# A change to a kernel

A Trainium2 kernel in Tile for eight cores. Each change is traced through the code before it is run; then its result is given, and at the end why.

## The inputs

From the reference program:

~~~python
kernel_name = 'mk_decoder_postln_d1_seqx_r8_0e14db'
~~~

The reference program's inputs, by name, type and shape, before any split over the cores:

~~~text
x: bfloat16 [32, 56, 128]
ctx_1024: bfloat16 [32, 1500, 128]
L0_attn_w_attn: bfloat16 [128, 384]
L0_attn_b_attn: bfloat16 [384]
L0_attn_w_proj: bfloat16 [128, 128]
L0_attn_b_proj: bfloat16 [128]
L0_xattn_wq: bfloat16 [128, 128]
L0_xattn_wk: bfloat16 [128, 128]
L0_xattn_wv: bfloat16 [128, 128]
L0_xattn_wo: bfloat16 [128, 128]
L0_xattn_rel_bias: bfloat16 [32, 16]
L0_ffn_w1_w: bfloat16 [512, 128]
L0_ffn_w1_s: bfloat16 [512]
L0_ffn_w2_w: bfloat16 [512, 128]
L0_ffn_w2_s: bfloat16 [512]
L0_ffn_h1_w: bfloat16 [512, 512]
L0_ffn_h1_s: bfloat16 [512]
L0_ffn_h2_w: bfloat16 [512, 512]
L0_ffn_h2_s: bfloat16 [512]
L0_ffn_w3_w: bfloat16 [128, 512]
L0_ffn_w3_s: bfloat16 [128]
~~~

## The kernel

This version passes the check below.

~~~python
import ml_dtypes
import numpy as np
import concourse.bass as bass
from concourse import mybir
BF = mybir.dt.bfloat16
F32 = mybir.dt.float32
I32 = mybir.dt.int32
ET = mybir.EngineType
ACTF = mybir.ActivationFunctionType
ALU = mybir.AluOpType
AX = mybir.AxisListType
NB, T, D, S, H = 4, 56, 128, 1500, 16
NT, P = 12, 125
EPS = 1e-5
CORES = ("core_a", "core_b", "hbm")
def input_shard_spec():
    spec = {
        "x": (CORES, None, None),
        "ctx_1024": (CORES, None, None),
    }
    for n in ("w1", "w2", "h1", "h2", "w3"):
        spec[f"L0_ffn_{n}_w"] = (CORES, None)
        spec[f"L0_ffn_{n}_s"] = (CORES,)
    return spec
def _bucket(rp):
    b = 16 if rp > 0 else 0
    a = abs(rp)
    if a < 8:
        return b + a
    return b + 7 + sum(a >= lim for lim in (8, 12, 16, 23, 32, 46, 64, 91))
def _consts():
    c = np.zeros((128, 362), np.float32)
    c[:, 0:128] = np.eye(128)
    for t in range(112):
        for s in range(112):
            if t // 56 != s // 56 or s > t:
                c[t, 128 + s] = -1e12
    for p in range(128):
        c[p, 240 + (p % 64) // 8] = 1.0
        c[p, 248 + (p // 8) % 2] = 1.0
    for k in range(56):
        c[k, 250 + 56 + k] = 1.0
    o = np.zeros((32, 305), np.float32)
    for k in range(305):
        o[_bucket(k - 55), k] = 1.0
    return c.astype(ml_dtypes.bfloat16), o.astype(ml_dtypes.bfloat16)
def _toep(td, j):
    a = td[:, :]
    return bass.AP(tensor=a.tensor, offset=a.offset + P * j, ap=[[1, P], [305, 16], [1, 56]])
def kernel(tc, ins, outs):
    nc = tc.nc
    c1, c2 = _consts()
    cblob = nc.inline_tensor(c1, name="kconsts")
    oblob = nc.inline_tensor(c2, name="konehot")
    with (
        tc.sbuf_pool(name="cst", bufs=1) as cp,
        tc.sbuf_pool(name="wk", bufs=3) as wp,
        tc.manual_schedule(engines={ET.PE, ET.Activation, ET.DVE}),
    ):
        _body(tc, ins, outs, cp, wp, cblob, oblob)
def _body(tc, ins, outs, cp, wp, cblob, oblob):
    nc = tc.nc
    pe, act, dve, pool, sp = nc.tensor, nc.scalar, nc.vector, nc.gpsimd, nc.sync
    x, ctx = ins["x"], ins["ctx_1024"]
    out = outs[0]
    def sb(shape, name, dt=BF):
        return cp.tile(shape, dt, name=name)
    def load(eng, shape, src, name, dt=BF):
        t = cp.tile(shape, dt, name=name)
        eng.dma_start(out=t[:], in_=src)
        return t
    xn = load(sp, [112, 2, 128], x[:, :, :].rearrange("(j i) t c -> (i t) j c", j=2), "xn")
    cst = load(act, [128, 362], cblob[:, :], "cst")
    brow = load(act, [1, 384], ins["L0_attn_b_attn"][:].unsqueeze(0), "brow")
    rel = sb([32, 2, 16], "rel")
    rtab = ins["L0_xattn_rel_bias"]
    batt = load(pool, [128, 1], ins["L0_attn_b_attn"][256:384].unsqueeze(1), "batt")
    wat = load(sp, [128, 384], ins["L0_attn_w_attn"][:, :], "wat")
    wpj = load(act, [128, 128], ins["L0_attn_w_proj"][:, :], "wpj")
    act.preload_act_table_set("natural_log_exp_and_others")
    bprj = load(pool, [1, 128], ins["L0_attn_b_proj"][:].unsqueeze(0), "bprj")
    pool.dma_start(out=rel[:, 0, :], in_=rtab[:, :])
    pool.dma_start(out=rel[:, 1, :], in_=rtab[31:32, :].to_broadcast([32, 16]))
    ident = cst[:, 0:128]
    id112 = cst[0:112, 0:112]
    mask = cst[0:112, 128:240]
    m8 = cst[:, 240:248]
    mpar = cst[:, 248:250]
    shid = cst[0:56, 250:362]
    ctxn = [sb([P, NT, 128], f"ctxn{b}") for b in range(NB)]
    ctxT = [sb([128, NT * P + 4], f"ctxT{b}") for b in range(NB)]
    kT = [sb([128, NT * P + 4], f"kT{b}") for b in range(NB)]
    vaug = [sb([128, NT, 8, 17], f"vaug{b}") for b in range(NB)]
    qbd = [sb([128, 8, 56], f"qbd{b}") for b in range(NB)]
    def load_ctx(b):
        sp.dma_start(out=ctxn[b][:, 0:2, :], in_=ctx[b, 0:250, :].rearrange("(j p) c -> p j c", p=P))
        sp.dma_start(out=ctxn[b][:, 2:12, :], in_=ctx[b, 250:1500, :].rearrange("(p j) c -> p j c", p=P))
    relx = sb([32, 16], "relx")
    tabr = sb([16, 305], "tabr")
    load_ctx(0)
    wkx = load(sp, [128, 128], ins["L0_xattn_wk"][:, :], "wkx")
    wqx = load(sp, [128, 128], ins["L0_xattn_wq"][:, :], "wqx")
    load_ctx(1)
    wvx = load(sp, [128, 128], ins["L0_xattn_wv"][:, :], "wvx")
    oneh = load(act, [32, 305], oblob[:, :], "oneh")
    w1n = load(sp, [64, 128], ins["L0_ffn_w1_w"][:, :], "w1n")
    w2n = load(sp, [64, 128], ins["L0_ffn_w2_w"][:, :], "w2n")
    h1n = load(sp, [64, 512], ins["L0_ffn_h1_w"][:, :], "h1n")
    h2n = load(sp, [64, 512], ins["L0_ffn_h2_w"][:, :], "h2n")
    w3n = load(sp, [16, 512], ins["L0_ffn_w3_w"][:, :], "w3n")
    load_ctx(2)
    won = load(sp, [128, 128], ins["L0_xattn_wo"][:, :], "won")
    load_ctx(3)
    scl = sb([64, 5], "scl")
    for k, nm in enumerate(("w1", "w2", "h1", "h2", "w3")):
        n = 16 if nm == "w3" else 64
        pool.dma_start(out=scl[0:n, k : k + 1], in_=ins[f"L0_ffn_{nm}_s"][:].unsqueeze(1))
    eps = sb([128, 1], "eps", F32)
    warm = sb([128, 128], "warm")
    dve.memset(warm[:], 0.0)
    dve.memset(eps[:], EPS)
    ones1 = sb([1, 112], "ones1")
    dve.memset(ones1[:], 1.0)
    pool.tensor_tensor(rel[:, 0, :], rel[:, 0, :], rel[:, 1, :], ALU.subtract)
    NW = 30
    wts = [sb([P, H, 64], f"wt{i}") for i in range(NW)]
    for b in range(NB):
        pool.memset(ctxT[b][:, NT * P :], 0.0)
        pool.memset(kT[b][:, NT * P :], 0.0)
    for b in range(NB):
        pool.memset(vaug[b][:, :, :, 16:17], 1.0)
    for i in range(NW):
        pool.memset(wts[i][:, :, 56:64], 1.0)
    sclf = sb([64, 5], "sclf", F32)
    pool.tensor_copy(sclf[:, 0:4], scl[:, 0:4])
    pool.tensor_copy(sclf[0:16, 4:5], scl[0:16, 4:5])
    for k, w in enumerate((w1n, w2n, h1n, h2n, w3n)):
        n = 16 if k == 4 else 64
        pool.tensor_scalar(w[:], w[:], sclf[0:n, k : k + 1], 1.0, ALU.mult, ALU.mult)
    wom = sb([128, 2, 128], "wom")
    mparf = sb([128, 2], "mparf", F32)
    pool.tensor_copy(mparf[:], mpar)
    for par in range(2):
        pool.tensor_scalar(wom[:, par, :], won[:], mparf[:, par : par + 1], 1.0, ALU.mult, ALU.mult)
    def wt(shape, name, dt=F32):
        return wp.tile(shape, dt, name=name, tag=name)
    def newton(var, n):
        v, y, a = wt([112, 1], "nv")[0:n], wt([112, 1], "ny")[0:n], wt([112, 1], "na")[0:n]
        dve.tensor_scalar(v, var, EPS, None, ALU.add)
        dve.tensor_scalar(y.bitcast(I32), v.bitcast(I32), -0.5, float(0x5F3759DF), ALU.mult, ALU.add)
        for _ in range(2):
            dve.tensor_tensor(a, y, y, ALU.mult)
            dve.scalar_tensor_tensor(a, a, -0.5, v, ALU.mult, ALU.mult)
            dve.scalar_tensor_tensor(y, a, 1.5, y, ALU.add, ALU.mult)
        return y
    def newton_pool(var, n, mean):
        v, y, a = wt([112, 1], "pv_")[0:n], wt([112, 1], "py_")[0:n], wt([112, 1], "pa_")[0:n]
        pool.tensor_scalar(v, var, EPS, 1.0, ALU.add, ALU.mult)
        pool.tensor_scalar(y.bitcast(I32), v.bitcast(I32), -0.5, float(0x5F3759DF), ALU.mult, ALU.add)
        for _ in range(2):
            pool.tensor_tensor(a, y, y, ALU.mult)
            pool.tensor_tensor(a, a, v, ALU.mult)
            pool.tensor_scalar(a, a, -0.5, 1.5, ALU.mult, ALU.add)
            pool.tensor_tensor(y, y, a, ALU.mult)
        return y
    def ln_act(var, n):
        r = wt([112, 1], "lr")[0:n]
        act.activation(r, var, ACTF.Ln, bias=eps[0:n, :])
        act.activation(r, r, ACTF.Exp, scale=-0.5)
        return r
    def stats(src, n):
        st, mv = wt([112, 6], "st"), wt([112, 2], "mv")
        dve.bn_stats(st[0:n], src)
        dve.bn_aggr(mv[0:n], st[0:n])
        return mv
    chp = tc.psum_pool(name="ch", bufs=4)
    flp = tc.psum_pool(name="fl", bufs=4)
    ch_pool, fl_pool = chp.__enter__(), flp.__enter__()
    def ch(shape, dt=F32):
        return ch_pool.tile(shape, dt, name="ch", tag="ch")
    def fl(shape, dt=F32):
        return fl_pool.tile(shape, dt, name="fl", tag="fl")
    x1 = sb([112, 2, 128], "x1")
    x1T = sb([128, 2, 112], "x1T")
    xT = sb([128, 2, 112], "xT")
    rsd = 1.0 / float(np.sqrt(np.float32(128)))
    xb = sb([112, 2, 128], "xb", F32)
    vp = sb([112, 2, 128], "vp")
    wvp = sb([128, 128], "wvp")
    wvT = sb([128, 128], "wvT")
    bvb = sb([128, 112], "bvb")
    eb = sb([P, 2, H, 56], "eb")
    qTs = [sb([128, 112], f"qTs{j}") for j in range(2)]
    kTs = [sb([128, 112], f"kTs{j}") for j in range(2)]
    def x_transpose(j):
        tp = ch([128, 112], BF)
        pe.transpose(tp[:], xn[:, j, :], id112)
        dve.tensor_copy(xT[:, j, :], tp[:])
    def attn_qk(j, mk, on_act):
        ps = []
        for k in range(2):
            ps.append(mk([128, 112]))
            pe.matmul(ps[k][:], lhsT=brow[0:1, k * 128 : k * 128 + 128], rhs=ones1[:], start=True, stop=False)
            pe.matmul(ps[k][:], lhsT=wat[:, k * 128 : k * 128 + 128], rhs=xT[:, j, :], start=False, stop=True)
        dve.tensor_scalar(qTs[j][:], ps[0][:], rsd, None, ALU.mult)
        (act.copy if on_act else dve.tensor_copy)(kTs[j][:], ps[1][:])
    nm = [sb([112, 1], f"nm{j}", F32) for j in range(2)]
    sm = [sb([112, 1], f"sm{j}", F32) for j in range(2)]
    rs = [sb([112, 1], f"rs{j}", F32) for j in range(2)]
    pex = [sb([112, 112], f"pex{j}") for j in range(2)]
    yv = [sb([112, 128], f"yv{j}", F32) for j in range(2)]
    def attn_soft(j, mk):
        sps = mk([112, 112])
        pe.matmul(sps[:], lhsT=id112, rhs=mask, start=True, stop=False)
        pe.matmul(sps[:], lhsT=qTs[j][:], rhs=kTs[j][:], start=False, stop=True)
        dve.tensor_reduce(nm[j][:], sps[:], AX.X, ALU.max, negate=True)
        return sps
    def attn_exp(j, sps):
        act.activation(pex[j][:], sps[:], ACTF.Exp, bias=nm[j][:], accum_out=sm[j][:])
    def attn_pT(j, mk):
        tp = mk([112, 112], BF)
        pe.transpose(tp[:], pex[j][:], id112)
        dve.reciprocal(rs[j][:], sm[j][:])
        pT = sb([112, 112], f"pT{j}")
        dve.tensor_copy(pT[:], tp[:])
        return pT
    def attn_av_mm(j, mk, pT):
        ps = mk([112, 128])
        pe.matmul(ps[:], lhsT=pT[:], rhs=vp[:, j, :], start=True, stop=True)
        return ps
    def attn_av_dve(j, ps):
        dve.scalar_tensor_tensor(yv[j][:], ps[:], rs[j][:], xb[:, j, :], ALU.mult, ALU.add)
        return stats(yv[j][:], 112)
    def attn_x1(j, mk, mv, r):
        dve.tensor_scalar(x1[:, j, :], yv[j][:], mv[:, 0:1], r, ALU.subtract, ALU.mult)
        tp = mk([128, 112], BF)
        pe.transpose(tp[:], x1[:, j, :], id112)
        dve.tensor_copy(x1T[:, j, :], tp[:])
    def ctx_tr(mk, b, r, e, n=4):
        tp = mk([128, 8, 128], BF)
        for i in range(n):
            pe.transpose(tp[:, i, 0:P], ctxn[b][:, r * 4 + i, :], ident[0:P, 0:P])
        e(ctxT[b][:, r * 4 * P : (r * 4 + n) * P].rearrange("p (i s) -> p i s", s=P), tp[:, 0:n, 0:P])
    def k_proj(mk, b, r, e):
        ps = mk([128, 512])
        pe.matmul(ps[:, 0:500], lhsT=wkx[:], rhs=ctxT[b][:, r * 500 : r * 500 + 500], start=True, stop=True)
        e(kT[b][:, r * 500 : r * 500 + 500], ps[:, 0:500])
    def v_proj(mk, b, r):
        ps = mk([128, 4, 128])
        for i in range(4):
            o = (r * 4 + i) * P
            pe.matmul(ps[:, i, :], lhsT=ctxT[b][:, o : o + 128], rhs=wvx[:], start=True, stop=True)
        dve.tensor_copy(vaug[b][:, r * 4 : r * 4 + 4, :, 0:16], ps[:].rearrange("p i (w e) -> p i w e", e=16))
    def q_proj(mk, b):
        ps = mk([128, 56])
        pe.matmul(ps[:], lhsT=wqx[:], rhs=x1T[:, b // 2, (b % 2) * 56 : (b % 2) * 56 + 56], start=True, stop=True)
        dve.tensor_tensor(
            qbd[b][:],
            ps[:].unsqueeze(1).to_broadcast([128, 8, 56]),
            m8.unsqueeze(2).to_broadcast([128, 8, 56]),
            ALU.mult,
        )
    wps = fl([128, 128])
    def warmup(n):
        for _ in range(n):
            pe.matmul(wps[:], lhsT=warm[:], rhs=warm[:], start=True, stop=True)
    warmup(25)
    x_transpose(0)
    dve.tensor_copy(bvb[:], batt[:].to_broadcast([128, 112]))
    warmup(3)
    attn_qk(0, ch, True)
    x_transpose(1)
    tp = fl([128, 128], BF)
    pe.transpose(tp[:], wat[:, 256:384], ident)
    act.copy(wvT[:], tp[:])
    warmup(3)
    sps = attn_soft(0, ch)
    ps = fl([128, 128])
    pe.matmul(ps[:], lhsT=wvT[:], rhs=wpj[:], start=True, stop=True)
    act.copy(wvp[:], ps[:])
    attn_exp(0, sps)
    ctx_tr(fl, 0, 2, dve.tensor_copy)
    ps = fl([112, 2, 128])
    for j in range(2):
        pe.matmul(ps[:, j, :], lhsT=xT[:, j, :], rhs=wvp[:], start=True, stop=True)
    act.copy(vp[:], ps[:])
    xp = ch([112, 2, 128])
    def xbias(j):
        pe.matmul(xp[:, j, :], lhsT=id112, rhs=xn[:, j, :], start=True, stop=False)
        pe.matmul(xp[:, j, :], lhsT=bvb[:], rhs=wpj[:], start=False, stop=False)
        pe.matmul(xp[:, j, :], lhsT=ones1[:], rhs=bprj[:], start=False, stop=True)
    xbias(0)
    pT = attn_pT(0, ch)
    xbias(1)
    act.copy(xb[:], xp[:])
    ctx_tr(fl, 0, 0, act.copy)
    ps_av = attn_av_mm(0, ch, pT)
    ctx_tr(fl, 0, 1, act.copy)
    mv = attn_av_dve(0, ps_av)
    r = ln_act(mv[:, 1:2], 112)
    k_proj(fl, 0, 0, act.copy)
    k_proj(fl, 0, 1, act.copy)
    act.activation(relx[:], rel[:, 0, :], ACTF.Exp)
    act.preload_act_table_set("exp_and_others")
    ctx_tr(fl, 1, 2, dve.tensor_copy)
    attn_x1(0, ch, mv, r)
    ctx_tr(fl, 1, 0, dve.tensor_copy)
    warmup(4)
    q_proj(ch, 0)
    ctx_tr(fl, 1, 1, dve.tensor_copy)
    k_proj(fl, 0, 2, dve.tensor_copy)
    warmup(9)
    flp.__exit__(None, None, None)
    chp.__exit__(None, None, None)
    mspm = tc.psum_pool(name="ms", bufs=2, reuse_waits="tile")
    scpm = tc.psum_pool(name="sc", bufs=3, reuse_waits="tile")
    msp, scp = mspm.__enter__(), scpm.__enter__()
    def ms(shape, dt=F32):
        return msp.tile(shape, dt, name="ms", tag="ms")
    wmine = sb([128, 704], "wmine")
    wall = sb([128, 11, 8, 64], "wall")
    def ffn_weights():
        tp = ms([128, 704], BF)
        pe.transpose(tp[:, 0:64], w1n[:], ident[0:64, 0:64])
        pe.transpose(tp[:, 64:128], w2n[:], ident[0:64, 0:64])
        for q, w in enumerate((h1n, h2n)):
            for k in range(4):
                o = 128 + q * 256 + k * 64
                pe.transpose(tp[:, o : o + 64], w[:, k * 128 : k * 128 + 128], ident[0:64, 0:64])
        for k in range(4):
            o = 640 + k * 16
            pe.transpose(tp[:, o : o + 16], w3n[:, k * 128 : k * 128 + 128], ident[0:16, 0:16])
        dve.tensor_copy(wmine[:], tp[:])
        with tc.collective(replica_groups=[list(range(8))], shared_outs=[wall[:]], sems=1) as cc:
            cc.remote_dma_broadcast_einops(
                wall[:],
                wmine[:].rearrange("p (k f) -> p k f", f=64),
                remote_sem=cc.sems[0],
                repeat="R p k f -> S p k R f",
            )
            cc.wait_inc(cc.sems[0], 16, acquire=[wall[:]])
    def W12(k, m):
        return wall[:, k, 2 * m : 2 * m + 2, :].rearrange("p r f -> p (r f)")
    def HW(q, k, m):
        return wall[:, 2 + q * 4 + k, 2 * m : 2 * m + 2, :].rearrange("p r f -> p (r f)")
    def W3(k):
        return wall[:, 10, :, k * 16 : k * 16 + 16]
    aT = sb([128, 2, 2, 56], "aT")
    aTu = sb([128, 2, 2, 56], "aTu")
    x2U = [sb([112, 128], "x2U0"), sb([56, 128], "x2U1"), sb([56, 128], "x2U2")]
    x2T = [sb([128, 112], "x2T0"), sb([128, 56], "x2T1"), sb([128, 56], "x2T2")]
    recs = sb([128, NB, 8], "recs", F32)
    pvt = {}
    def fin_norm(b):
        o = pvt.pop(b)
        an = sb([128, 8, 16], f"an{b}")
        dve.reciprocal(recs[:, b, :], o[:, :, 16])
        dve.tensor_tensor(an[:], o[:, :, 0:16], recs[:, b, :].unsqueeze(2).to_broadcast([128, 8, 16]), ALU.mult)
        return an
    def fin_tr(b, mk, an):
        tp = mk([128, 2, 64], BF)
        pe.transpose(tp[:].rearrange("p q t -> p (q t)"), an[:].rearrange("p w d -> p (w d)"), ident)
        dst = aTu[:, :, b, :] if b < 2 else aT[:, b - 2, :, :]
        dve.tensor_copy(dst, tp[:, :, 0:56])
    def finish(b, mk):
        fin_tr(b, mk, fin_norm(b))
    def unit_mm(u, mk):
        n = 112 if u == 0 else 56
        y2 = mk([n, 128])
        pe.matmul(
            y2[:],
            lhsT=id112 if u == 0 else ident[0:112, 56 * (u - 1) : 56 * (u - 1) + 56],
            rhs=x1[:, 0 if u == 0 else 1, :],
            start=True,
            stop=False,
        )
        for par in range(2):
            lhsT = aTu[:, par].rearrange("p b t -> p (b t)") if u == 0 else aT[:, u - 1, par, :]
            pe.matmul(y2[:], lhsT=lhsT, rhs=wom[:, par, :], start=False, stop=(par == 1))
        return y2
    def unit_tr(u, mk):
        n = 112 if u == 0 else 56
        tp = mk([128, n], BF)
        pe.transpose(tp[:], x2U[u][:], ident[0:n, 0:n])
        dve.tensor_copy(x2T[u][:], tp[:])
    ustate = {}
    def unit_a(u):
        n = 112 if u == 0 else 56
        y2 = unit_mm(u, ms)
        y2s = sb([n, 128], f"y2s{u}", F32)
        dve.tensor_copy(y2s[:], y2[:])
        mv = stats(y2s[:], n)
        ustate[u] = (y2s, mv, newton_pool(mv[0:n, 1:2], n, None))
    def unit_a1():
        y2 = unit_mm(1, ms)
        y2s = sb([56, 128], "y2s1", F32)
        dve.tensor_copy(y2s[:], y2[:])
        mv = stats(y2s[:], 56)
        ustate[1] = (y2s, mv, newton(mv[0:56, 1:2], 56))
    def unit_x(u):
        n = 112 if u == 0 else 56
        y2s, mv, r = ustate[u]
        dve.tensor_scalar(x2U[u][:], y2s[:], mv[0:n, 0:1], r, ALU.subtract, ALU.mult)
    hA1 = sb([128, 4, 112], "hA1")
    def early_w12(p):
        ps = ms([128, 2, 2, 112])
        for k in range(2):
            for m in range(2):
                pe.matmul(ps[:, k, m, :], lhsT=W12(k, 2 * p + m), rhs=x2T[0][:], start=True, stop=True)
        e = wt([128, 2, 112], "e")
        act.activation(e[:], ps[:, 0], ACTF.Tanh, scale=0.5)
        dve.scalar_tensor_tensor(e[:], e[:], 1.0, ps[:, 0], ALU.add, ALU.mult)
        dve.scalar_tensor_tensor(hA1[:, 2 * p : 2 * p + 2, :], e[:], 0.5, ps[:, 1], ALU.mult, ALU.mult)
    def scores(g, keep):
        b, i = divmod(g, NT)
        ps = [scp.tile([128, 2, 512], F32, name="sc", tag="sc") for _ in range(2)]
        for _ in range(keep):
            pe.matmul(ps[0][:, 0, 0:448], lhsT=ident, rhs=ctxT[0][:, 0:448], start=True, stop=True)
        for k in range(2):
            o = (i + k) * P
            for q in range(2):
                pe.matmul(
                    ps[k][:, q, 0:448],
                    lhsT=kT[b][64 * q : 64 * q + 64, o : o + 128],
                    rhs=qbd[b][64 * q : 64 * q + 64].rearrange("p h t -> p (h t)"),
                    start=True,
                    stop=True,
                )
        for k in range(2):
            act.activation(
                wts[(g + k) % NW][:, :, 0:56].rearrange("p (q h) t -> p q h t", q=2),
                ps[k][0:P, :, 0:448].rearrange("p q (h t) -> p q h t", t=56),
                ACTF.Exp,
            )
    def ebm(b, i):
        w = wts[(b * NT + i) % NW]
        pool.tensor_tensor(w[:, :, 0:56], w[:, :, 0:56], eb[:, i, :, ::-1], ALU.mult)
    def pv(g):
        b, i = divmod(g, NT)
        if i == 2:
            pvt[b] = ms([128, 8, 17])
        w = wts[g % NW]
        for k in range(8):
            pe.matmul(
                pvt[b][:, k, :],
                lhsT=w[:, 2 * k : 2 * k + 2, :].rearrange("p h t -> p (h t)"),
                rhs=vaug[b][0:P, i, k, :],
                start=(i == 2 and k == 0),
                stop=(i == (11 if b == 3 else 1)),
                skip_group_check=True,
            )
    st = {}
    def tab():
        tbp = ms([16, 305])
        pe.matmul(tbp[:], lhsT=relx[:], rhs=oneh[:], start=True, stop=True)
        dve.tensor_copy(tabr[:], tbp[:])
        td = nc.dram_tensor("toep", [16, 305], BF)
        sp.dma_start(out=td[:, :], in_=tabr[:])
        for j in range(2):
            sp.dma_start(out=eb[:, j], in_=_toep(td, j))
    def X2():
        attn_qk(1, ms, False)
    def X3():
        st["s"] = attn_soft(1, ms)
        attn_exp(1, st["s"])
    def X5():
        st["pT"] = attn_pT(1, ms)
    def X6():
        st["mv"] = attn_av_dve(1, attn_av_mm(1, ms, st["pT"]))
        st["r"] = newton_pool(st["mv"][:, 1:2], 112, None)
    def X7():
        attn_x1(1, ms, st["mv"], st["r"])
    def PVs(b, a, c):
        return [lambda g=b * NT + i: pv(g) for i in range(a, c)]
    def Tj(b):
        return [lambda: ctx_tr(ms, b, 0, dve.tensor_copy, 8), lambda: ctx_tr(ms, b, 2, dve.tensor_copy)]
    def Kj(b):
        return [lambda r=r: k_proj(ms, b, r, dve.tensor_copy) for r in range(3)]
    def Vj(b):
        return [lambda r=r: v_proj(ms, b, r) for r in range(3)]
    Qj = [lambda b=b: q_proj(ms, b) for b in range(NB)]
    EB = [[lambda b=b, i=i: ebm(b, i) for i in range(2)] for b in range(NB)]
    FN = [lambda b=b: st.__setitem__(("an", b), fin_norm(b)) for b in range(NB)]
    FT = [lambda b=b: fin_tr(b, ms, st[("an", b)]) for b in range(NB)]
    T1, T2, T3 = Tj(1), Tj(2), Tj(3)
    K1, K2, K3 = Kj(1), Kj(2), Kj(3)
    V0, V1, V2, V3 = Vj(0), Vj(1), Vj(2), Vj(3)
    def PVo(b, *ii):
        return [lambda g=b * NT + i, f=(b, i): pv(g) for i in ii]
    plan = [
        [K1[0], tab],
        [K1[1], X2],
        [K1[2], X3],
        [Qj[1], X5, V0[0]],
        [X6, V0[1], ffn_weights],
        [V0[2], T2[1]],
        [T2[0]] + PVo(0, 2, 3) + EB[0],
        [K2[0]] + PVo(0, 4, 5, 6),
        [K2[1]] + PVo(0, 7, 8, 9) + [X7],
        [K2[2]] + PVo(0, 10, 11, 0, 1),
        [FN[0], Qj[2], FT[0], V1[0]] + EB[1],
        [V1[1], T3[0], T3[1], V1[2]],
        [K3[0]] + PVo(1, 2, 3, 4),
        [K3[1]] + PVo(1, 5, 6, 7) + EB[2],
        [K3[2]] + PVo(1, 8, 9, 10),
        [V2[0]] + PVo(1, 11, 0, 1),
        [FN[1], Qj[3], FT[1], V2[1]],
        [lambda: unit_a(0), V2[2], V3[0]],
        [V3[1]] + PVo(2, 2, 3, 4, 5),
        [lambda: unit_x(0)] + PVo(2, 6, 7, 8, 9) + EB[3] + [lambda: unit_tr(0, ms), V3[2]],
        PVo(2, 10, 11, 0, 1) + [FN[2]],
        PVo(3, 2, 3, 4, 5),
        [FT[2]] + PVo(3, 6, 7) + [lambda: unit_a1()],
        PVo(3, 8, 9, 0, 1, 10) + [lambda: early_w12(1)],
    ]
    before = {21: lambda: early_w12(0)}
    for k, jobs in enumerate(plan):
        if k in before:
            before[k]()
        scores(2 * k, 1 if 0 < k < 5 else 0)
        for f in jobs:
            f()
    act.preload_act_table_set("gelu_and_others")
    unit_x(1)
    hB1 = sb([128, 4, 112], "hB1")
    hC = [sb([128, 4, 112], "hC0"), sb([128, 4, 56], "hC1"), sb([128, 4, 56], "hC2")]
    def hid(mk, q, src, n, ms_=range(4), ps=None):
        ps = ps if ps is not None else mk([128, 4, n])
        for m in ms_:
            for k in range(4):
                pe.matmul(ps[:, m, :], lhsT=HW(q, k, m), rhs=src[:, k, :], start=(k == 0), stop=(k == 3))
        return ps
    for f in PVo(3, 11):
        f()
    an3 = fin_norm(3)
    scpm.__exit__(None, None, None)
    mspm.__exit__(None, None, None)
    tlp = tc.psum_pool(name="tl", bufs=8, reuse_waits="tile")
    tl_pool = tlp.__enter__()
    def tl(shape, dt=F32):
        return tl_pool.tile(shape, dt, name="tl", tag="tl")
    def w12(u):
        uv = [tl([128, 4, 56]) for _ in range(2)]
        for k in range(2):
            for m in range(4):
                pe.matmul(uv[k][:, m, :], lhsT=W12(k, m), rhs=x2T[u][:], start=True, stop=True)
        th = sb([128, 4, 56], f"th{u}", F32)
        act.activation(th[:], uv[0][:], ACTF.Tanh, scale=0.5)
        return uv, th
    def silu(u, uv, th):
        h = sb([128, 4, 56], f"hA_{u}")
        dve.scalar_tensor_tensor(th[:], th[:], 1.0, uv[0][:], ALU.add, ALU.mult)
        dve.scalar_tensor_tensor(h[:], th[:], 0.5, uv[1][:], ALU.mult, ALU.mult)
        return h
    def gelu(src, n, name):
        h = sb([128, 4, n], name)
        act.activation(h[:], src[:], ACTF.Gelu)
        return h
    def w3_out(u):
        n = 112 if u == 0 else 56
        y3 = tl([n, 128])
        pe.matmul(y3[:], lhsT=ident[0:n, 0:n], rhs=x2U[u][:], start=True, stop=False)
        for k in range(4):
            pe.matmul(y3[:], lhsT=hC[u][:, k, :], rhs=W3(k), start=False, stop=(k == 3))
        return y3
    def ln3_pool(u, y3):
        n = 112 if u == 0 else 56
        y3s = sb([n, 128], f"y3s{u}", F32)
        dve.tensor_copy(y3s[:], y3[:])
        mv = stats(y3s[:], n)
        return y3s, mv, newton_pool(mv[0:n, 1:2], n, None)
    fin = [sb([112, 128], "fin0"), sb([56, 128], "fin1"), sb([56, 128], "fin2")]
    every = [sb([112, 8, 128], "every0"), sb([56, 8, 128], "every1"), sb([56, 8, 128], "every2")]
    outv = out[:, :, :].rearrange("(r q) t c -> q t r c", q=4)
    outv2 = out[:, :, :].rearrange("(r j i) t c -> j (i t) r c", j=2, i=2)
    unit_tr(1, tl)
    fin_tr(3, tl, an3)
    uv1, th1 = w12(1)
    y2 = unit_mm(2, tl)
    ps = hid(tl, 0, hA1, 112)
    act.activation(hB1[:], ps[:], ACTF.Gelu)
    mv2 = stats(y2[:], 56)
    hA_1 = silu(1, uv1, th1)
    r2 = newton(mv2[0:56, 1:2], 56)
    dve.tensor_scalar(x2U[2][:], y2[:], mv2[0:56, 0:1], r2, ALU.subtract, ALU.mult)
    ps = hid(tl, 0, hA_1, 56)
    hB_1 = gelu(ps, 56, "hB_1")
    ps = hid(tl, 1, hB1, 112)
    act.activation(hC[0][:], ps[:], ACTF.Gelu)
    unit_tr(2, tl)
    ps = hid(tl, 1, hB_1, 56)
    act.activation(hC[1][:], ps[:], ACTF.Gelu)
    uv2, th2 = w12(2)
    hA_2 = silu(2, uv2, th2)
    y3 = w3_out(0)
    l0 = ln3_pool(0, y3)
    ps = hid(tl, 0, hA_2, 56)
    hB_2 = gelu(ps, 56, "hB_2")
    y31 = w3_out(1)
    mv1 = stats(y31[:], 56)
    ps = hid(tl, 1, hB_2, 56)
    act.activation(hC[2][:], ps[:], ACTF.Gelu)
    act.preload_act_table_set("natural_log_exp_and_others")
    r1 = ln_act(mv1[0:56, 1:2], 56)
    with tc.collective(replica_groups=[list(range(8))], shared_outs=[e[:] for e in every], sems=3) as cc:
        def send(u, y, mv, r, dst):
            n = 112 if u == 0 else 56
            dve.tensor_scalar(fin[u][:], y[:], mv[0:n, 0:1], r, ALU.subtract, ALU.mult)
            cc.remote_dma_broadcast_einops(every[u][:], fin[u][:], remote_sem=cc.sems[u], repeat="R p f -> S p R f")
            cc.wait_inc(cc.sems[u], 16, acquire=[every[u][:]])
            sp.dma_start(out=dst, in_=every[u][:])
        send(0, *l0, outv2[0])
        send(1, y31, mv1, r1, outv[2])
        y3 = w3_out(2)
        mv = stats(y3[:], 56)
        r = ln_act(mv[0:56, 1:2], 56)
        send(2, y3, mv, r, outv[3])
    tlp.__exit__(None, None, None)
~~~

## The check

Each version is built for the chip and then run in the instruction-level simulator with its race detector on. The run must end, and the outputs must be finite and agree with the reference within bounds. A version can fail by a data race, a semaphore race, a deadlock, NaN or inf, wrong values, a read of memory that it has not written, or a refusal by the build. The simulator fills memory that was never written with NaN and refuses most reads of bytes that still belong to an earlier tile. Tile gives a tile its slot at its first write; tiles of one tag take their slots in the order in which the code first writes them, while other ready work may be reordered; a deadlock over slots is found when the kernel is built.

## Change 1, to the kernel above

~~~diff
--- before.py
+++ after.py
@@ -197,13 +197,16 @@
         pe.transpose(tp[:], xn[:, j, :], id112)
         dve.tensor_copy(xT[:, j, :], tp[:])
     def attn_qk(j, mk, on_act):
-        ps = []
+        if on_act:
+            ps = [mk([128, 112])[:] for _ in range(2)]
+        else:
+            p2 = mk([128, 2, 112])
+            ps = [p2[:, 0, :], p2[:, 1, :]]
         for k in range(2):
-            ps.append(mk([128, 112]))
-            pe.matmul(ps[k][:], lhsT=brow[0:1, k * 128 : k * 128 + 128], rhs=ones1[:], start=True, stop=False)
-            pe.matmul(ps[k][:], lhsT=wat[:, k * 128 : k * 128 + 128], rhs=xT[:, j, :], start=False, stop=True)
-        dve.tensor_scalar(qTs[j][:], ps[0][:], rsd, None, ALU.mult)
-        (act.copy if on_act else dve.tensor_copy)(kTs[j][:], ps[1][:])
+            pe.matmul(ps[k], lhsT=brow[0:1, k * 128 : k * 128 + 128], rhs=ones1[:], start=True, stop=False)
+            pe.matmul(ps[k], lhsT=wat[:, k * 128 : k * 128 + 128], rhs=xT[:, j, :], start=False, stop=True)
+        dve.tensor_scalar(qTs[j][:], ps[0], rsd, None, ALU.mult)
+        (act.copy if on_act else dve.tensor_copy)(kTs[j][:], ps[1])
     nm = [sb([112, 1], f"nm{j}", F32) for j in range(2)]
     sm = [sb([112, 1], f"sm{j}", F32) for j in range(2)]
     rs = [sb([112, 1], f"rs{j}", F32) for j in range(2)]
@@ -309,7 +312,7 @@
     q_proj(ch, 0)
     ctx_tr(fl, 1, 1, dve.tensor_copy)
     k_proj(fl, 0, 2, dve.tensor_copy)
-    warmup(9)
+    warmup(5)
     flp.__exit__(None, None, None)
     chp.__exit__(None, None, None)
     mspm = tc.psum_pool(name="ms", bufs=2, reuse_waits="tile")
@@ -409,8 +412,11 @@
                 pe.matmul(ps[:, k, m, :], lhsT=W12(k, 2 * p + m), rhs=x2T[0][:], start=True, stop=True)
         e = wt([128, 2, 112], "e")
         act.activation(e[:], ps[:, 0], ACTF.Tanh, scale=0.5)
-        dve.scalar_tensor_tensor(e[:], e[:], 1.0, ps[:, 0], ALU.add, ALU.mult)
-        dve.scalar_tensor_tensor(hA1[:, 2 * p : 2 * p + 2, :], e[:], 0.5, ps[:, 1], ALU.mult, ALU.mult)
+        def a():
+            dve.scalar_tensor_tensor(e[:], e[:], 1.0, ps[:, 0], ALU.add, ALU.mult)
+        def b():
+            dve.scalar_tensor_tensor(hA1[:, 2 * p : 2 * p + 2, :], e[:], 0.5, ps[:, 1], ALU.mult, ALU.mult)
+        return a, b
     def scores(g, keep):
         b, i = divmod(g, NT)
         ps = [scp.tile([128, 2, 512], F32, name="sc", tag="sc") for _ in range(2)]
@@ -505,23 +511,22 @@
         [K3[2]] + PVo(1, 8, 9, 10),
         [V2[0]] + PVo(1, 11, 0, 1),
         [FN[1], Qj[3], FT[1], V2[1]],
-        [lambda: unit_a(0), V2[2], V3[0]],
-        [V3[1]] + PVo(2, 2, 3, 4, 5),
-        [lambda: unit_x(0)] + PVo(2, 6, 7, 8, 9) + EB[3] + [lambda: unit_tr(0, ms), V3[2]],
-        PVo(2, 10, 11, 0, 1) + [FN[2]],
+        [lambda: unit_a(0), V2[2]] + PVo(2, 2, 3),
+        [V3[0]] + PVo(2, 4, 5, 6, 7),
+        [V3[1], lambda: unit_x(0)] + PVo(2, 8, 9, 10, 11) + EB[3],
+        [lambda: unit_tr(0, ms)] + PVo(2, 0, 1) + [FN[2], V3[2]],
         PVo(3, 2, 3, 4, 5),
         [FT[2]] + PVo(3, 6, 7) + [lambda: unit_a1()],
-        PVo(3, 8, 9, 0, 1, 10) + [lambda: early_w12(1)],
+        PVo(3, 8, 9, 0, 1, 10) + [lambda: st.__setitem__("s0b", early_w12(1))],
     ]
-    before = {21: lambda: early_w12(0)}
+    before = {21: lambda: [f() for f in early_w12(0)]}
     for k, jobs in enumerate(plan):
         if k in before:
             before[k]()
-        scores(2 * k, 1 if 0 < k < 5 else 0)
+        scores(2 * k, 1 if 0 < k < 4 else 0)
         for f in jobs:
             f()
     act.preload_act_table_set("gelu_and_others")
-    unit_x(1)
     hB1 = sb([128, 4, 112], "hB1")
     hC = [sb([128, 4, 112], "hC0"), sb([128, 4, 56], "hC1"), sb([128, 4, 56], "hC2")]
     def hid(mk, q, src, n, ms_=range(4), ps=None):
@@ -533,9 +538,10 @@
     for f in PVo(3, 11):
         f()
     an3 = fin_norm(3)
+    unit_x(1)
+    st["s0b"][0]()
     scpm.__exit__(None, None, None)
-    mspm.__exit__(None, None, None)
-    tlp = tc.psum_pool(name="tl", bufs=8, reuse_waits="tile")
+    tlp = tc.psum_pool(name="tl", bufs=6, reuse_waits="tile")
     tl_pool = tlp.__enter__()
     def tl(shape, dt=F32):
         return tl_pool.tile(shape, dt, name="tl", tag="tl")
@@ -563,45 +569,40 @@
         for k in range(4):
             pe.matmul(y3[:], lhsT=hC[u][:, k, :], rhs=W3(k), start=False, stop=(k == 3))
         return y3
-    def ln3_pool(u, y3):
-        n = 112 if u == 0 else 56
-        y3s = sb([n, 128], f"y3s{u}", F32)
-        dve.tensor_copy(y3s[:], y3[:])
-        mv = stats(y3s[:], n)
-        return y3s, mv, newton_pool(mv[0:n, 1:2], n, None)
     fin = [sb([112, 128], "fin0"), sb([56, 128], "fin1"), sb([56, 128], "fin2")]
     every = [sb([112, 8, 128], "every0"), sb([56, 8, 128], "every1"), sb([56, 8, 128], "every2")]
     outv = out[:, :, :].rearrange("(r q) t c -> q t r c", q=4)
     outv2 = out[:, :, :].rearrange("(r j i) t c -> j (i t) r c", j=2, i=2)
+    fin_tr(3, tl, an3)
     unit_tr(1, tl)
-    fin_tr(3, tl, an3)
+    st["s0b"][1]()
+    y2 = unit_mm(2, tl)
     uv1, th1 = w12(1)
-    y2 = unit_mm(2, tl)
+    mv2 = stats(y2[:], 56)
+    r2 = newton(mv2[0:56, 1:2], 56)
+    dve.tensor_scalar(x2U[2][:], y2[:], mv2[0:56, 0:1], r2, ALU.subtract, ALU.mult)
     ps = hid(tl, 0, hA1, 112)
     act.activation(hB1[:], ps[:], ACTF.Gelu)
-    mv2 = stats(y2[:], 56)
+    unit_tr(2, tl)
     hA_1 = silu(1, uv1, th1)
-    r2 = newton(mv2[0:56, 1:2], 56)
-    dve.tensor_scalar(x2U[2][:], y2[:], mv2[0:56, 0:1], r2, ALU.subtract, ALU.mult)
+    ps0 = hid(tl, 1, hB1, 112, range(2))
+    uv2, th2 = w12(2)
+    hid(tl, 1, hB1, 112, range(2, 4), ps0)
+    act.activation(hC[0][:], ps0[:], ACTF.Gelu)
+    hA_2 = silu(2, uv2, th2)
     ps = hid(tl, 0, hA_1, 56)
     hB_1 = gelu(ps, 56, "hB_1")
-    ps = hid(tl, 1, hB1, 112)
-    act.activation(hC[0][:], ps[:], ACTF.Gelu)
-    unit_tr(2, tl)
-    ps = hid(tl, 1, hB_1, 56)
-    act.activation(hC[1][:], ps[:], ACTF.Gelu)
-    uv2, th2 = w12(2)
-    hA_2 = silu(2, uv2, th2)
-    y3 = w3_out(0)
-    l0 = ln3_pool(0, y3)
+    y30 = w3_out(0)
     ps = hid(tl, 0, hA_2, 56)
     hB_2 = gelu(ps, 56, "hB_2")
+    mv0 = stats(y30[:], 112)
+    r0 = newton(mv0[:, 1:2], 112)
+    ps = hid(tl, 1, hB_1, 56)
+    ps2 = hid(tl, 1, hB_2, 56)
+    act.activation(hC[1][:], ps[:], ACTF.Gelu)
+    act.activation(hC[2][:], ps2[:], ACTF.Gelu)
     y31 = w3_out(1)
-    mv1 = stats(y31[:], 56)
-    ps = hid(tl, 1, hB_2, 56)
-    act.activation(hC[2][:], ps[:], ACTF.Gelu)
     act.preload_act_table_set("natural_log_exp_and_others")
-    r1 = ln_act(mv1[0:56, 1:2], 56)
     with tc.collective(replica_groups=[list(range(8))], shared_outs=[e[:] for e in every], sems=3) as cc:
         def send(u, y, mv, r, dst):
             n = 112 if u == 0 else 56
@@ -609,10 +610,13 @@
             cc.remote_dma_broadcast_einops(every[u][:], fin[u][:], remote_sem=cc.sems[u], repeat="R p f -> S p R f")
             cc.wait_inc(cc.sems[u], 16, acquire=[every[u][:]])
             sp.dma_start(out=dst, in_=every[u][:])
-        send(0, *l0, outv2[0])
+        send(0, y30, mv0, r0, outv2[0])
+        mv1 = stats(y31[:], 56)
+        r1 = ln_act(mv1[0:56, 1:2], 56)
+        y32 = w3_out(2)
+        mv = stats(y32[:], 56)
+        r = ln_act(mv[0:56, 1:2], 56)
         send(1, y31, mv1, r1, outv[2])
-        y3 = w3_out(2)
-        mv = stats(y3[:], 56)
-        r = ln_act(mv[0:56, 1:2], 56)
-        send(2, y3, mv, r, outv[3])
+        send(2, y32, mv, r, outv[3])
     tlp.__exit__(None, None, None)
+    mspm.__exit__(None, None, None)
~~~

### Trace

1. Hunks in order.
 - `attn_qk`: for j=1 one PSUM tile `p2` [128,2,112] replaces two; for j=0 both tiles are obtained before the loop.
 - `warmup(9)` becomes 5.
 - `early_w12` returns its two DVE steps as closures.
 - Plan rows 17 to 20 are re-cut, row 23 stores the closures in `st["s0b"]`, and `before[21]` runs both.
 - The keep-warm matmuls stop at k=4.
 - `unit_x(1)` and closure `a` move behind `fin_norm(3)`.
 - `ms` stays open to the end, and `tl` drops from 8 to 6 slots.
 - The tail is reordered, `ln3_pool` is removed, `ps0` is filled in two parts, and `y30` is normalised straight from PSUM.
 - Inside the collective, the unit 2 arithmetic precedes `send(1)`.

2. Does `p2` break accumulation? It takes 2*112*4 = 896 bytes, one bank. Columns 0..111 get `brow` with start, then `wat` with stop; after that columns 112..223 start. The Trainium skill (PSUM) says the second start clears the bank's bits but not its data. The first group has already had its last matmul, so its sums stay. Both readers for j=1 are on DVE and are written after all four matmuls, so the bank dependency puts them after the last write. The K=1 matmul sits at row 0 and the K=128 one covers that row too, so they do not form two disjoint row tiles running side by side. This part holds.

3. For j=0 the elements are already APs (`mk(...)[:]`) and the uses drop the `[:]`. First writes still come in order k=0, k=1. DVE reads one bank and ACT the other. `warmup(5)` and the shorter keep range remove only writes to scratch results; at k=4 `ps[0]` is still written by its own start matmul before the Exp. No wait or value hangs on them.

4. Plan rows, operands of the PV jobs. Row 17 runs `scores(34)`, then `unit_a(0)`, `V2[2]`, pv(26), pv(27). Weights g=26,27 come from k=13, and `EB[2]` (g=24,25) ran at k=13 too. `V2[0]` ran at k=15, V2[1] at 16, V2[2] at 17, so blocks 2..11 are ready for rows 17, 18, 19. Row 20 does i=0,1, whose weights sit in wts[24], wts[25]; the next writer would be g=54, which never comes. `pvt[2]` opens at i==2, the first of its jobs, and ends with i==1, the stop condition for b=2. The count is 2+4+4+2 = 12.

5. Batch 3: `V3[0]` row 18, `V3[1]` row 19, `V3[2]` row 20. pv(3) uses i=2..5 in row 21, 6,7 in row 22, then 8,9,0,1,10, and 11 after the loop. All `vaug[3]` parts are written earlier. `EB[3]` at k=19 follows scores g=36,37 of k=18. Weights g=12..17 are overwritten at k=21..23 after their pv in rows 12 to 15.

6. Can the two `ms` slots lock up? `FN[1]` in row 16 is the last reader of `pvt[1]`, before `pvt[2]` opens. In row 17 the y2 tile is copied by DVE, V2[2] is copied, then pvt[2] takes one slot. V3[0], V3[1] and the `unit_tr(0)` tile go through the other, each read at once. FN[2] ends pvt[2], then V3[2] and `early_w12(0)` follow, whose closures run immediately. pvt[3] opens in row 21; FT[2], `unit_a1` and early_w12(1) pass through the other slot. The last stays held until `st["s0b"][1]()`. After it no code asks `ms` for a tile, so holding both slots blocks nobody.

7. Chain for unit 0: `unit_a(0)` needs `aTu` from FT[0] and FT[1], row 16. `unit_x(0)` is row 19, `unit_tr(0)` row 20, and early_w12(0) reads `x2T[0]` before row 21. `wall` comes from row 4. The pool-side `py_` tile is not requested again while it is held.

8. Deferred closures: is `e` or `ps` reused under them? Tag "e" has three slots and only two requests. `ps` lives in `ms`, whose exit now stands on the last line. ACT Tanh writes `e` before closure `a` on DVE, so ACT and DVE do not read that bank together: `a` needs `e`. The first reader of the `hA1` half p=1 is `hid(tl, 0, hA1, 112)`, traced after closure `b`. Dependencies therefore exist.

9. Pool nesting and banks: `ms` 2 banks, `sc` 3*2 = 6. `sc` exits first, `tl` takes 6 banks of one, total 8, then `tl` exits before `ms`. The largest `tl` tile is [128,4,112] F32, 1792 bytes. It fits.

10. Six `tl` slots against in-order PE. Tile 1 fin_tr, 2 unit_tr(1), 3 y2, 4 and 5 uv1, 6 hid(hA1): six in all. Tile 7 is unit_tr(2), and tiles 1, 2 and 3 have all their readers written earlier. At w12(2) the live ones are ps0 and two uv2 tiles; uv1's last reader `silu(1, ...)` is earlier. Later y30 plus `ps` and `ps2` is three; at y32 only y31 and perhaps y30 remain. No slot wait points at a later instruction.

11. Does the split `ps0` lose data? m=0,1 finish, w12(2) writes other banks, then m=2,3 start in ps0's bank. Bits are cleared, data of m=0,1 stays, and nothing accumulates on it again. ACT reads after both halves. `hid` accepts `ms_` and `ps` positionally in that order.

12. Tail reads: `aT` b=3 is written by `fin_tr(3)` before `unit_mm(2)`. `x2U[1]` is written by unit_x(1) before unit_tr(1). `x2U[2]` precedes unit_tr(2), and `x2T[2]` precedes w12(2). hB_1, hB_2, hC[1] and hC[2] are each written before use. DVE reading `y30` from PSUM has one PSUM tensor input in bn_stats and in tensor_scalar, which is legal.

13. Small tags, three slots: `mv` holds mv1 and the last one while mv0 ends in send(0). `ny` holds unit 1's until unit_x(1), then r2, then r0. `lr` holds r1 and r together. Is any rewritten while held? r1 and r are the second and third `lr` requests, so both survive until their sends.

14. ACT tables: Tanh and Gelu all come before the switch to the ln/exp set; both `ln_act` calls of the tail come after it.

15. Collective: broadcasts keep order 0, 1, 2 with own semaphores and one wait of 16 each. The added DVE, ACT and PE work touches neither `every` nor `fin` outside its unit. How the collective is lowered is not printed.

16. Nothing found fails. The riskiest new access is closure `b` reading the `ms` bank after `tl` opens; `mspm.__exit__` on the last line closes it. The forecast is a pass, with residual doubt in the builder's handling of the collective and slots.

Verdict before the run: it passes the check (chance of passing: 87 in 100).

### Result

The version passed the check.

## Why change 1 passed

A near version deadlocked:

~~~text
concourse.bass_interp.DeadlockException: Deadlock detected!
Core 0, ins I-1357, BassTilePoolBoundary (release boundary of pool ms) from kernel.py::544 deadlocked waiting for instruction I-1373, InstTensorScalarPtr from kernel.py::418 to complete in instruction I-1357
Core 0, ins I-1357, BassTilePoolBoundary (release boundary of pool ms) from kernel.py::544 deadlocked waiting for instruction I-1858, BassTileRelease from test.py::541 to start in instruction I-1357
[cut]
~~~

From that version to this one:

~~~diff
--- before.py
+++ after.py
@@ -542,6 +542,5 @@
     st["s0b"][0]()
     scpm.__exit__(None, None, None)
-    mspm.__exit__(None, None, None)
-    tlp = tc.psum_pool(name="tl", bufs=8, reuse_waits="tile")
+    tlp = tc.psum_pool(name="tl", bufs=6, reuse_waits="tile")
     tl_pool = tlp.__enter__()
     def tl(shape, dt=F32):
@@ -621,2 +620,3 @@
         send(2, y32, mv, r, outv[3])
     tlp.__exit__(None, None, None)
+    mspm.__exit__(None, None, None)
~~~

The riskiest place is the `ms` tile of `early_w12(1)`. Its second DVE step, closure `b`, still reads `ps[:, 1]` when `st["s0b"][1]()` is issued, after `fin_tr(3, tl, an3)` and `unit_tr(1, tl)` have used the new pool `tl`. This is safe because `mspm.__exit__` is now the last line and `tlp` has `bufs=6`. The two `ms` banks stay with `ms`, and `tl` takes the six that `sc` gives up, which makes 8.

In the near version `mspm.__exit__` stood before `tlp`, which had `bufs=8`. Its message shows the release boundary of pool ms (I-1357) waiting for I-1373, an InstTensorScalarPtr, and for a tile release. I-1373 is closure `b`: the message places it at line 418, and by the hunk headers that is the `hA1` line inside `def b()`, as line 544 is `mspm.__exit__`. The rest of the cycle was cut, but the code suggests it: the DVE copies out of the `tl` tiles precede `b` in the manually scheduled DVE order. Those copies need transposes into `tl`, and `tl` could not take its banks until the boundary had passed.

The rule comes from the message together with the code: a pool's closing boundary waits for every use of its tiles, so no such use may stand behind work that needs the boundary. In the passing version no `tl` work depends on the release of `ms`.

On a chip. No chip run of this version is shown, and a pass in the simulator leaves that open.

The trace in hindsight. The forecast was right. Step 16 decided it by naming closure `b` and the last-line `mspm.__exit__`, with steps 6, 8 and 9 supporting it: both `ms` slots held, `b` traced before the reader of `hA1`, and 2 + 6 banks.

Steps 15 and 16 left the lowering of the collective open. The pass alone does not show that lowering. By how the tools work, `wait_inc` as called here only declares that the semaphore will gain 16 and holds no engine; this core's later accesses to the `every[u]` named in `acquire` wait for it, and the arithmetic for unit 2 makes none, so it can stand before `send(1)`. The trace did not spell out the cycle that an early `mspm.__exit__` would cause; the near version's message supplies its edge from the boundary to closure `b`, and the code suggests the rest.

To carry over. When part of a tile's readers is deferred past the opening of another PSUM pool, check that the old pool's exit comes after the last deferred reader, and that both pools' banks together fit in eight.
